# A change to a kernel

A Trainium2 kernel in raw Bass. Each change is traced through the code before it is run; then its result is given, and at the end why.

## The inputs

From the reference program:

~~~python
kernel_name = 'mk_decoder_postln_d1_seqx_r4_3c8a14'
~~~

The reference program's inputs, by name, type and shape:

~~~text
x: float32 [16, 128, 256]
ctx_1024: float32 [16, 128, 256]
L0_attn_wq: float32 [16, 256, 16]
L0_attn_bq: float32 [16, 1, 16]
L0_attn_wk: float32 [16, 256, 16]
L0_attn_bk: float32 [16, 1, 16]
L0_attn_wv: float32 [16, 256, 16]
L0_attn_bv: float32 [16, 1, 16]
L0_attn_wo: float32 [256, 256]
L0_attn_bo: float32 [256]
L0_xattn_w: float32 [256]
L0_xattn_u: float32 [256]
L0_ffn_Wg: float32 [8, 256]
L0_ffn_W1: float32 [8, 256, 1024]
L0_ffn_b1: float32 [8, 1024]
L0_ffn_W2: float32 [8, 1024, 256]
L0_ffn_b2: float32 [8, 256]
~~~

## The kernel

This version passes the check below. Parts that the changes do not touch are left out, as marked.

~~~python
import itertools
from contextlib import ExitStack
import concourse.bass as bass
from concourse import mybir
F32 = mybir.dt.float32
F32R = mybir.dt.float32r
F16 = mybir.dt.float16
BF16 = mybir.dt.bfloat16
ALU = mybir.AluOpType
ACT = mybir.ActivationFunctionType
AX_X = mybir.AxisListType.X
P = 128
EPS = 1e-5
def decoder_layer(nc, x, ctx_in, wq, wk, wv, wo, cols, bv, bo, wg, w1, b1, w2, b2, out):
    B, S, D = x.shape
    E, _, F = w1.shape
# ... lines 17 to 19 left out
    HC = H // C
    HQ = HC // 2
    FC = F // P
# ... lines 23 to 25 left out
    TOK = PAIR * S
    BOTH = 2 * TOK
    VW = DH + 1
    TWO = 2 * DH
    QUADS = PAIR * C * 2
    UNITS = PAIR * C
    PW = C * F // G
    assert S == P and C == 2 and DH == 16 and BOTH == 512 and NPAIR * PAIR == B
# ... lines 34 to 67 left out
    FIRST_ITEM = list(itertools.accumulate((len(line) for line in ITEMS), initial=0))
# ... lines 69 to 77 left out
    def places(p):
        if p == 0:
            return {}
        at = EARLY[p - 1] if p <= len(EARLY) else {s: FIRST_ITEM[JOIN[p]] + at for s, at in STEADY.items()}
        return {s: item for s, item in at.items() if p not in AHEAD or s not in (X, X_LOW, QK, V)}
    AT = [places(p) for p in range(NPAIR)]
    def steps(item):
        return [(p, s) for p in range(NPAIR) for s, at in AT[p].items() if at == item]
    with ExitStack() as ctx:
        def sb(name, shape, dt=F32):
            return ctx.enter_context(nc.sbuf_tensor(name, shape, dt))
# ... lines 89 to 94 stand in the diff
        ones = sb("ones", [P, S])
        proj_hi = sb("proj_hi", [P, 4, C, D], F32R)
        proj_lo = sb("proj_lo", [P, 4, C, D], F32R)
        bqk = sb("bqk", [P, 2, C])
        bq_scaled = sb("bq_scaled", [P, C])
        bv_all = sb("bv_all", [P, D])
        bo_all = sb("bo_all", [P, D])
        wu = sb("wu", [P, 2, C])
        decay = sb("decay", [P, 2, C])
        decay_row = sb("decay_row", [P, 2, C, S])
# ... lines 105 to 114 left out
        ctx_sb = sb("ctx_sb", [P, PAIR, D])
        x_bo = sb("x_bo", [P, PAIR, D])
        xt_hi = sb("xt_hi", [P, C, PAIR * S], F32R)
        xt_lo = sb("xt_lo", [P, C, PAIR * S], F32R)
        q_hi = sb("q_hi", [P, C, PAIR * S], F32R)
        q_lo = sb("q_lo", [P, C, PAIR * S], F32R)
        k_both = sb("k_both", [P, 2, C, PAIR * S])
        kd = sb("kd", [P, 2, C, 2, PAIR * S], F32R)
        v_all = sb("v_all", [P, PAIR, D])
# ... lines 124 to 130 stand in the diff
        p_hi = sb("p_hi", [P, 2, 2, HQ, S], F16)
        p_lo = sb("p_lo", [P, 2, 2, HQ, S], F16)
        inv_sum = sb("inv_sum", [P, UNITS, HC])
        att = sb("att", [P, PAIR, D])
        att_hi = sb("att_hi", [P, C, PAIR * S], F32R)
        att_lo = sb("att_lo", [P, C, PAIR * S], F32R)
        y1 = sb("y1", [P, PAIR, D])
        spare = sb("spare", [P, 1])
        stats = sb("stats", [P, PAIR, 6])
# ... lines 140 to 142 left out
        ctx_t = sb("ctx_t", [P, C, PAIR, S])
        exp_k = sb("exp_k", [P, C, PAIR, S])
        exp_uk = sb("exp_uk", [P, C, PAIR, S])
        inc_a = sb("inc_a", [P, C, PAIR, S])
        inc_b = sb("inc_b", [P, C, PAIR, S])
        mix_all = sb("mix", [P, C, PAIR, S])
# ... lines 149 to 176 left out
        down_two = ctx.enter_context(nc.psum_tensor("down_ps", [P, 2, 512], F32))
        bank_two = [ctx.enter_context(nc.psum_tensor(f"bank{i}", [P, 2, 512], F32)) for i in range(2)]
        up_ps = [up_two[:, i] for i in range(2)]
        down_ps = [down_two[:, i] for i in range(2)]
        bank = [bank_two[i // 2][:, i % 2] for i in range(4)]
# ... lines 182 to 197 left out
        def by_head(t):
            return t.rearrange("p (h t) -> p h t", h=HQ)
# ... lines 200 to 206 left out
        masks_made = sem("masks_made")
# ... lines 208 to 224 left out
        xt_ready = sem("xt_ready")
        q_ps = sem("q_ps")
        k_ps = sem("k_ps")
        v_ps = sem("v_ps")
        q_hi_ready = sem("q_hi_ready")
        q_ready = sem("q_ready")
        k_hi_ready = sem("k_hi_ready")
        k_rest_ready = sem("k_rest_ready")
        kd_ready = sem("kd_ready")
# ... lines 234 to 239 stand in the diff
        pt_hi_ready = sem("pt_hi_ready")
        pt_ready = sem("pt_ready")
        p_hi_ready = sem("p_hi_ready")
        p_lo_ready = sem("p_lo_ready")
        pt_loaded = [sem(f"pt_loaded{i}") for i in range(2)]
        pv_ps = sem("pv_ps")
        pv_summed = sem("pv_summed")
        inv_ready = sem("inv_ready")
        att_ready = sem("att_ready")
# ... lines 249 to 295 left out
        kept_loaded = [[sem(f"kept_loaded{i}_{q}") for q in range(G)] for i in range(2)]
        up_done = sem("up_done")
        gelu_done = sem("gelu_done")
        h_hi_ready = sem("h_hi_ready")
        h_ready = sem("h_ready")
        down_done = sem("down_done")
        added = sem("added")
        CONSTS = 7
        def first(p):
# ... lines 305 to 310 stand in the diff
            return p >= 2
        def ahead(p):
            return p in AHEAD
        def place_ahead(p):
            return AHEAD.index(p)
        def x_ahead(p):
            return h_all[:, place_ahead(p), :].rearrange("p (j d) -> p j d", j=PAIR)
        def xt(p):
            if ahead(p):
                return by_chunk(h_hi[:, place_ahead(p), :]), by_chunk(h_lo[:, place_ahead(p), :])
            return xt_hi[:], xt_lo[:]
        def rows_of(t, half):
            return t[:, half].rearrange("p i h t -> p (i h t)").bitcast(F32)
# ... lines 324 to 329 left out
        def ahead_bank(p, s):
            return {HEAD_X: up_ps[1], HEAD_K_0: (bank[3], up_ps[1])[place_ahead(p)], HEAD_K: (bank[3], up_ps[1])[place_ahead(p)], HEAD_Q: (bank[1], bank[3])[place_ahead(p)],
                    HEAD_V: (bank[2], up_ps[1])[place_ahead(p)]}[s]
        def turns(p):
            return UNITS * (p - 2)
        def head_banks(p):
            if second(p):
# ... lines 337 to 350 left out
        def back_bank(b, c):
            return by_chunk(bank[0])[:, c, :] if second(b) else bank[c][:, 0:TOK]
        def logits_bank(b):
            return bank[0] if first(b) else bank[2]
        def gate_banks(b):
            return (down_ps[1], down_ps[1]) if first(b) else (bank[1], bank[3]) if second(b) else (bank[0], bank[0])
        def score_banks(p, u):
            if first(p) and u == 1:
                return up_two, down_two
            if second(p) and u < 2:
                return bank_two[1], down_two
            return bank_two
        def by_tile_head(t, half=0):
            return t[:, :, half * 2 * S:(half + 1) * 2 * S].rearrange("p b (a t) -> p b a t", a=2)
        def half(p, u):
            return u // 3 if first(p) else u % 2
# ... lines 367 to 374 left out
        def _(sp):
# ... lines 376 to 403 left out
            def turn_probs(p, u):
                if u >= 2:
                    sp.wait_ge(pv_ps, QUADS * p + 2 * (u - 1))
                sp.wait_ge(p_hi_ready, turns(p) + u + 1)
                sp.dma_start_transpose(pt_hi[:, u % 2].rearrange("p i h t -> p (i h) t"),
                                       p_hi[:, u % 2].rearrange("p i h t -> p (i h t)")).then_inc(pt_loaded[u % 2], 16)
                sp.wait_ge(p_lo_ready, turns(p) + u + 1)
# ... lines 411 to 419 left out
            def load_heads(p):
                sp.wait_ge(heads_stored, 16 * 3 * len(AHEAD[1:]))
                for i in range(2):
                    sp.wait_ge(pt_loaded[i], 32 * (turns(p) // 2))
# ... lines 424 to 433 left out
            sp.dma_start(bv_all[:], bv.rearrange("(a d) -> a d", a=1).to_broadcast([P, D])).then_inc(bv_loaded, 16)
            for m in range(3):
                load_piece(m)
            sp.dma_start(bo_all[:], bo.rearrange("(a d) -> a d", a=1).to_broadcast([P, D])).then_inc(consts_loaded, 16)
# ... lines 438 to 458 left out
            for n in range(VISITS):
                for k in range(len(ITEMS[n])):
                    for p, s in steps(FIRST_ITEM[n] + k):
                        if s in TURN and by_dma(p):
# ... lines 463 to 470 left out
                    for p, s in steps(FIRST_ITEM[n] + k):
                        if s == X_BIAS and second(p):
                            load_x(p + 1)
                        if s == K_COPY and p > 1 and p + 1 < NPAIR:
# ... lines 475 to 485 left out
        def _(pe):
            def product(ps, hi, lo, rhs_hi, rhs_lo, first=True, last=True):
                nc.tensor.matmul(ps, hi, rhs_hi, start=first, stop=False)
                nc.tensor.matmul(ps, hi, rhs_lo, start=False, stop=False)
                return nc.tensor.matmul(ps, lo, rhs_hi, start=False, stop=last)
            def project(ps, which, c, x_hi, x_lo):
                for kc in range(C):
                    cols = slice(c * P, (c + 1) * P)
                    mm = product(ps, proj_hi[:, which, kc, cols], proj_lo[:, which, kc, cols],
                                 x_hi[:, kc, :], x_lo[:, kc, :], kc == 0, kc == C - 1)
                return mm
            def project_rows(ps, which, j, rows_hi, rows_lo):
                for kc in range(C):
                    rows = slice(j * S, (j + 1) * S)
                    mm = product(ps, rows_hi[:, kc, rows], rows_lo[:, kc, rows],
                                 proj_hi[:, which, kc, :], proj_lo[:, which, kc, :], kc == 0, kc == C - 1)
                return mm
            def turn(dst, src):
                for c in range(C):
                    for j in range(PAIR):
                        mm = nc.tensor.transpose(dst[:, c, j * S:(j + 1) * S], src[:, j, c * P:(c + 1) * P], ident[:])
                return mm
            def scores(p, u):
                c, j = divmod(u, PAIR)
                rows = slice(j * S, (j + 1) * S)
                if j == 0:
                    pe.wait_ge(kd_ready, C * p + c + 1)
                    pe.wait_ge(q_ready, C * p + (c + 1 if first(p) else C))
# ... lines 514 to 520 stand in the diff
                if first(p) and u == 1:
                    pe.wait_ge(k_rest_ready, C)
                    pe.wait_ge(q_ready, C)
                    pe.wait_ge(v_step, 1)
                if first(p) and u == 2:
                    pe.wait_ge(probs_ready, 2)
                for last, (q, k) in enumerate(((q_hi, 0), (q_hi, 1), (q_lo, 0))):
                    for r in range(HC // 2):
                        at = slice(r * TWO, (r + 1) * TWO)
                        mm = nc.tensor.matmul(by_tile_head(score_banks(p, u)[r // 2], half(p, u))[:, r % 2], q[at, c, rows],
# ... lines 531 to 536 stand in the diff
                if first(p) and u == 2:
                    pe.wait_ge(pt_ready, 4)
                if first(p) and u == 3:
                    pe.wait_ge(probs_ready, QUADS)
                if not first(p) and u % 2 == 0:
                    if direct(p):
                        pe.wait_ge(probs_ready, QUADS * p + 2 * u + 4)
                    else:
                        pe.wait_ge(shifted, QUADS * (p - DIRECT) + 2 * u + 4)
                if second(p) and u == 1:
                    pe.wait_ge(route_step, 1)
                for i in range(2):
                    g = 2 * u + i
                    pe.wait_ge(probs_ready, QUADS * p + (g + 1))
                    for h in range(HQ):
                        mm = nc.tensor.transpose(by_head(turned(p, u)[i])[:, h, :], probs[:, u % 2, i, h, :], ident[:])
                    mm.then_inc(pt_ps, 1)
            def weigh_values(p, u):
                c, j = divmod(u, PAIR)
                if u == 0:
                    pe.wait_ge(v_step, 5 * (p + 1))
# ... lines 558 to 564 stand in the diff
                    pe.wait_ge(pt_loaded[u % 2], 32 * ((turns(p) + u) // 2 + 1))
                for i in range(2):
                    if not by_dma(p):
                        pe.wait_ge(pt_ready, QUADS * p + (2 * u + i + 1))
                    for h in range(HQ):
                        slot = i * HQ + h
                        ps = value_bank(p, u)[:, slot * 3 * VW:(slot + 1) * 3 * VW]
                        head = c * HC + i * HQ + h
                        hi, lo = pt_hi[:, u % 2, i, h, :], pt_lo[:, u % 2, i, h, :]
                        nc.tensor.matmul(ps, hi, v_cat[:, j, head, :], start=True, stop=False, skip_group_check=True)
                        mm = nc.tensor.matmul(ps[:, 0:2 * VW], lo, v_cat[:, j, head, 0:2 * VW], start=False, stop=True,
                                              skip_group_check=True)
                    mm.then_inc(pv_ps, 1)
            def go_ahead(p, s):
                a = place_ahead(p)
                ps = ahead_bank(p, s)
                if s == HEAD_X:
# ... lines 582 to 588 left out
                if s == HEAD_K_0:
# ... lines 590 to 593 left out
                if s == HEAD_K:
                    project(by_chunk(ps)[:, 1, :], 1, 1, *xt(p)).then_inc(head_ps, 1)
                if s == HEAD_Q:
# ... lines 597 to 601 left out
                    project(by_chunk(ps)[:, 1, :], 0, 1, *xt(p)).then_inc(head_ps, 1)
                if s == HEAD_V:
                    if a == 0:
                        pe.wait_ge(att_t_ready, 1)
                    else:
                        pe.wait_ge(head_laid, 3 + 1)
                    project_rows(by_tile(ps)[:, 0, :], 2, 0, *xt(p))
                    project_rows(by_tile(ps)[:, 1, :], 2, 1, *xt(p)).then_inc(head_ps, 1)
            def attend(p, s):
# ... lines 611 to 616 stand in the diff
                        pe.wait_ge(att_ready, 1)
                    if p > 1:
                        pe.wait_ge(y1_sum, p)
                    turn(by_chunk(x_ps), x_in).then_inc(xt_ps, 1)
                if s == QK:
                    if p > 1:
                        pe.wait_ge(ctx_t_ready, p)
                    if p > 2:
                        pe.wait_ge(route_step, 5 * (p - 1) + 1)
# ... lines 626 to 631 left out
                if s == V:
# ... lines 633 to 636 left out
                if s == SCORES[0]:
                    if second(p):
# ... lines 639 to 645 left out
                for u in range(UNITS):
                    if s == SCORES[u]:
                        scores(p, u)
                    if s == TURN[u] and not by_dma(p):
# ... lines 650 to 667 left out
                if s == BACK:
                    pe.wait_ge(mix_ready, p + 1)
                    for j in range(PAIR):
                        for c in range(C):
                            mm = nc.tensor.transpose(by_tile(bank[0])[:, j, c * P:(c + 1) * P], mix[:, c, j, :], ident[:])
                    mm.then_inc(x2_ps, 1)
            def route(b, part):
                if part == 0:
# ... lines 676 to 678 left out
                    for c in range(C):
                        for t in range(PAIR):
                            mm = nc.tensor.transpose(back_bank(b, c)[:, t * S:(t + 1) * S], x2_all[:, b % 2, t, c * P:(c + 1) * P], ident[:])
                        mm.then_inc(x2t_ps, 1)
                if part == 1:
# ... lines 684 to 686 left out
                        pe.wait_ge(k_rest_ready, C * (b + 2))
                    pe.wait_ge(x2t_ready, C * (b + 1))
                    for t in range(PAIR):
                        rows = slice(t * S, (t + 1) * S)
                        ps = logits_bank(b)[:, t * 2 * E:(t + 1) * 2 * E]
                        for kc in range(C):
                            nc.tensor.matmul(ps, x2t_hi[:, kc, b % 3, rows], wg_both[:, kc].rearrange("p k e -> p (k e)"),
                                             start=kc == 0, stop=False, skip_group_check=True)
                            mm = nc.tensor.matmul(ps[:, 0:E], x2t_lo[:, kc, b % 3, rows], wg_both[:, kc, 0, :],
# ... lines 696 to 702 stand in the diff
                        mm = nc.tensor.transpose(gate_banks(b)[0][0:3 * E, t * S:(t + 1) * S],
                                                 gate_all[:, t].rearrange("p k e -> p (k e)").bitcast(F32), ident[:])
                    mm.then_inc(gate_t_ps, 1)
                if part == 5:
                    pe.wait_ge(gate_t_ready, b + 1)
                    if first(b):
                        pe.wait_ge(dve_setup, DVE_SETUP)
                    for t in range(PAIR):
                        mm = nc.tensor.matmul(by_tile(gate_banks(b)[1])[:, t, :], gate_t[:, t * S:(t + 1) * S], b2_all[:], start=True, stop=True)
                    mm.then_inc(b2_ps, 1)
            def tokens(t, kc, n):
                at = [p % 3 for p in ring(n)]
                if len(at) == 1:
                    return t[:, kc, at[0], :]
                return t[:, kc, at[0]:at[1] + 1:at[1] - at[0], :]
# ... lines 718 to 722 left out
            def up(n, u):
# ... lines 724 to 736 left out
                if units(n) == FC:
                    cols = slice(u * P, (u + 1) * P)
                    for kc in range(C):
                        mm = product(up_ps[unit % 2].rearrange("p (a t) -> p a t", a=2), w1h[:, kc, cols], w1l[:, kc, cols],
                                     tokens(x2t_hi, kc, n), tokens(x2t_lo, kc, n), kc == 0, kc == C - 1)
                else:
                    for k in range(2):
                        cols = slice((2 * u + k) * P, (2 * u + k + 1) * P)
                        if unit == 0:
# ... lines 746 to 749 left out
                            pe.wait_ge(x2t_ready, C)
                            for kc in range(C):
                                mm = nc.tensor.matmul(ps, w1h[:, kc, cols], tokens(x2t_lo, kc, n), start=False, stop=kc == C - 1)
                        for kc in range(0 if unit == 0 else C):
                            mm = product(up_ps[unit % 2][:, k * TOK:(k + 1) * TOK], w1h[:, kc, cols], w1l[:, kc, cols],
                                         tokens(x2t_hi, kc, n), tokens(x2t_lo, kc, n), kc == 0, kc == C - 1)
                mm.then_inc(up_done, 1)
            def down(n, u):
                unit = FIRST_UNIT[n] + u
                weights(n, 1, u * G // units(n))
                pe.wait_ge(h_ready, unit + 1)
                pairs = len(active(n))
                if n == 1 and u == 0:
                    pe.wait_ge(x2_biased, 1)
                for k in range(2 // pairs):
                    c = u if pairs == 2 else 2 * u + k
                    for a in sorted(range(pairs), key=lambda a: freed(n, a)):
                        if c == 0 and freed(n, a):
                            pe.wait_ge(added, freed(n, a))
                        for j in range(PAIR):
                            cols = slice((k + a) * TOK + j * S, (k + a) * TOK + (j + 1) * S)
                            ps = by_tile(down_ps[down_banks(n)[a]])[:, j, :]
                            hi, lo = h_hi[:, unit % HALF, cols], h_lo[:, unit % HALF, cols]
                            nc.tensor.matmul(ps, hi, w2h[:, c, :], start=c == 0 and j == 0, stop=False, skip_group_check=True)
                            nc.tensor.matmul(ps, hi, w2l[:, c, :], start=False, stop=False, skip_group_check=True)
                            mm = nc.tensor.matmul(ps, lo, w2h[:, c, :], start=False, stop=c == FC - 1 and j == PAIR - 1,
                                                  skip_group_check=True)
                mm.then_inc(down_done, 1)
            def idle_ones(times):
                for _ in range(times):
                    nc.tensor.matmul(bank[1][:, 0:S], ones[:], ones[:], start=True, stop=True)
            def idle_products(ps, times):
                for _ in range(times):
                    nc.tensor.matmul(ps, proj_hi[:, 0, 0, 0:P], proj_hi[:, 0].rearrange("p c d -> p (c d)"), start=True, stop=True)
# ... lines 784 to 789 stand in the diff
                    route(p, ROUTE.index(s))
                if (p, s) == (0, X):
                    idle_ones(3)
                if (p, s) == (0, V):
                    idle_products(bank[3], 3)
                if (p, s) == (0, W_3):
                    idle_products(bank[3], 4)
                if (p, s) == (0, CTX):
                    idle_products(bank[3], 2)
# ... lines 799 to 811 left out
        def _(act):
# ... lines 813 to 819 left out
            def copy_k(p, c):
                head_or(p, k_ps, chunk_done(p, c))
                nc.scalar.activation(k_both[:, 0, c, :].bitcast(F32R), k_chunk(p, c), ACT.Identity, bias=bqk[:, 1, c:c + 1]).then_inc(k_hi_ready, 1)
            def copy_q(p, c):
                head_or(p, q_ps, chunk_done(p, c))
                nc.scalar.activation(q_hi[:, c, :], q_chunk(p, c), ACT.Identity, bias=bq_scaled[:, c:c + 1]).then_inc(q_hi_ready, 1)
            def attend(p, s):
                x_ps = ahead_bank(p, HEAD_X) if ahead(p) else head_banks(p)[0]
                if s in (X, HEAD_X):
                    act.wait_ge(xt_ps, p + 1)
                    nc.scalar.activation(xt(p)[0], by_chunk(x_ps), ACT.Copy).then_inc(xt_hi_ready, 1)
                if s in HEAD:
                    act.wait_ge(head_ps, 3 * place_ahead(p) + HEAD.index(s) + 1)
                    nc.scalar.activation(laid_by(p, HEAD.index(s)), ahead_bank(p, s), ACT.Copy).then_inc(head_laid, 1)
                for c in range(C):
                    if s == K_COPY:
                        copy_k(p, c)
                    if s == Q_COPY or s == K_COPY and first(p):
                        copy_q(p, c)
                    if s == DIAGONAL[c] and second(p):
                        act.wait_ge(k_rest_ready, C * (p + 1))
                        for a in range(2):
                            i = nc.scalar.activation(kd[:, :, c, a, :], k_both[:, :, c, :], ACT.Copy, scale=parity[:, a:a + 1])
                        i.then_inc(kd_ready, 1)
                for u in range(UNITS):
# ... lines 845 to 857 stand in the diff
                            nc.scalar.activation(probs[:, u % 2, i], probs[:, u % 2, i], ACT.Exp).then_inc(probs_ready, 1)
                    if s == TURN[u] and by_dma(p):
                        for i in range(2):
                            act.wait_ge(probs_ready, QUADS * p + (2 * u + i + 1))
                        if turns(p) + u > 1:
                            act.wait_ge(pt_loaded[u % 2], 32 * ((turns(p) + u) // 2))
                        nc.scalar.activation(p_hi[:, u % 2], probs[:, u % 2], ACT.Copy).then_inc(p_hi_ready, 1)
                    if s == TURN[u] and not by_dma(p):
                        for i in range(2):
                            g = 2 * u + i
                            act.wait_ge(pt_ps, QUADS * p + (g + 1))
                            if u > 1:
                                act.wait_ge(pv_ps, QUADS * p + (g - 3))
                            nc.scalar.activation(pt_hi[:, u % 2, i], by_head(turned(p, u)[i]), ACT.Copy).then_inc(pt_hi_ready, 1)
                if s == ATT:
                    act.wait_ge(att_t_ps, p + 1)
                    nc.scalar.activation(att_hi[:], by_chunk(bank[2]), ACT.Copy).then_inc(att_hi_ready, 1)
                if s == CTX:
                    act.wait_ge(ctx_t_ps, p + 1)
                    nc.scalar.activation(ctx_t[:], by_cjt(bank[1]), ACT.Copy).then_inc(ctx_t_ready, 1)
                if s == XEXP:
                    act.wait_ge(y1t_ps, p + 1)
                    k = by_cjt(bank[0])
                    nc.scalar.activation(inc_b[:, :, :, 2:S], k[:, :, :, 1:S - 1], ACT.Exp, scale=-1.0).then_inc(exp_minus_ready, 1)
                    nc.scalar.activation(exp_k[:], k, ACT.Exp).then_inc(exp_k_ready, 1)
                    for c in range(C):
                        a = nc.scalar.activation(exp_uk[:, c], k[:, c], ACT.Exp, bias=wu[:, 1, c:c + 1])
                    a.then_inc(exps_ready, 1)
            def route(b, part):
                if part == 0:
                    if second(b):
                        act.wait_ge(x2t_ps, C * (b + 1))
                        nc.scalar.activation(x2t_hi[:, :, b % 3, :], by_chunk(bank[0]), ACT.Copy).then_inc(x2t_hi_ready, C)
                    for c in range(0 if second(b) else C):
                        act.wait_ge(x2t_ps, C * b + (c + 1))
                        nc.scalar.activation(x2t_hi[:, c, b % 3, :], bank[c][:, 0:TOK], ACT.Copy).then_inc(x2t_hi_ready, 1)
                if part == 3:
                    act.wait_ge(route_step, 5 * b + 3)
                    nc.scalar.activation(route_exps[:], logits[:], ACT.Exp).then_inc(route_exp, 1)
                if part == 4:
                    act.wait_ge(gate_t_ps, b + 1)
                    nc.scalar.activation(gate_t[:], gate_banks(b)[0][0:3 * E, 0:TOK], ACT.Copy).then_inc(gate_t_ready, 1)
            def hidden_hi(n, u):
# ... lines 901 to 904 left out
                nc.scalar.activation(h_hi[:, unit % HALF, :], h_all[:, unit % HALL, :], ACT.Copy).then_inc(h_hi_ready, 1)
            def hidden(n, u):
# ... lines 907 to 910 left out
                for k in range(FC // units(n)):
                    col, wide = e * FC + u * FC // units(n) + k, BOTH * units(n) // FC
                    a = nc.scalar.activation(h_all[:, unit % HALL, k * wide:(k + 1) * wide],
                                             up_ps[unit % 2][:, k * wide:(k + 1) * wide],
                                             ACT.Gelu_apprx_tanh, bias=b1_all[:, col:col + 1])
                a.then_inc(gelu_done, 1)
            def split_hi(n, i, q):
                m = sequence(n, i, q)
                act.wait_ge(raw_loaded[m % RAW], 16 * (m // RAW + 1))
                if i == 1 and n > 0:
                    act.wait_ge(down_done, last_reader(n - 1, q) + 1)
                if 0 < n < E:
                    act.wait_ge(kept[i][q], 16 * 2 * n)
                nc.scalar.activation(piece((w1_hi, w2_hi)[i], i, q), raw(m, i), ACT.Copy)\
                    .then_inc((w1_hi_ready, w2_hi_ready)[i], 1)
# ... lines 926 to 931 stand in the diff
                split_projection(i)
            act.wait_ge(cols_loaded, 16 * 2)
            nc.scalar.activation(bq_scaled[:], bqk[:, 0, :], ACT.Copy, scale=DH ** -0.5).then_inc(act_setup, 1)
            act.wait_ge(act_setup, 1)
            for p, s in FIRST_ACT:
                if (p, s) == (3, HEAD_Q):
                    nc.scalar.activation(spare[:], ones[:, 0:1], ACT.Gelu_apprx_tanh)
                attend(p, s)
                if first(p) and s == V:
                    nc.scalar.activation(decay[:, 0, :], wu[:, 0, :], ACT.Exp, scale=-1.0)
                    nc.scalar.activation(decay[:, 1, :], wu[:, 0, :], ACT.Exp).then_inc(decay_ready, 1)
                    act.wait_ge(decay_ready, 1)
                    act.wait_ge(dve_setup, 1)
                    for i in range(2):
                        for c in range(C):
                            a = nc.scalar.activation(decay_row[:, i, c, :], ones[:], ACT.Copy, scale=decay[:, i, c:c + 1])
                    a.then_inc(decay_rows, 1)
                    for i, q in FIRST_SPLIT[(0, V)]:
                        split_hi(0, i, q)
                    act.wait_ge(consts_loaded, 16 * CONSTS)
                    nc.scalar.activation(b2_hi[:], b2_raw[:], ACT.Copy).then_inc(act_setup, 1)
                    nc.scalar.activation(wg_both[:, :, 0, :], wg_raw[:], ACT.Copy).then_inc(act_setup, 1)
                if s != V:
# ... lines 955 to 983 left out
        def _(dve):
# ... lines 985 to 1001 left out
            def rest(dst, src, bias, hi):
                return nc.vector.scalar_tensor_tensor(out=dst, in0=src, scalar=bias, in1=hi.bitcast(F32), op0=ALU.add, op1=ALU.subtract)
# ... lines 1004 to 1009 left out
            def diagonal(p, c):
                dve.wait_ge(k_rest_ready, C * p + c + 1)
                for a in range(2):
                    i = nc.vector.tensor_scalar(kd[:, :, c, a, :], k_both[:, :, c, :], parity[:, a:a + 1], None, ALU.mult)
# ... lines 1014 to 1020 left out
            def attend(p, s):
                x_ps, _, _, v_bank = head_banks(p)
                if ahead(p):
                    x_ps, v_bank = ahead_bank(p, HEAD_X), landing(2)
                if s in (X_LOW, HEAD_X):
                    dve.wait_ge(xt_hi_ready, p + 1)
                    low(xt(p)[1], by_chunk(x_ps), xt(p)[0]).then_inc(xt_ready, 1)
                for c in range(C):
                    if s == (K_LOW if not first(p) else (K_LOW, K_LOW_1)[c]):
                        low_k(p, c)
                    if s == (Q_LOW if not first(p) else (Q_LOW, Q_LOW_1)[c]):
                        low_q(p, c)
                    if s == DIAGONAL[c] and not second(p):
# ... lines 1034 to 1046 left out
                for u in range(UNITS):
                    c, j = divmod(u, PAIR)
                    if s == SHIFT[u]:
                        for i in range(2):
                            g = 2 * u + i
                            dve.wait_ge(scores_ps, QUADS * p + (g + 1 if first(p) and u < 2 else 4 * (u // 2) + 4))
                            nc.vector.tensor_reduce(neg_max[:, g, :].rearrange("p (b a) -> p b a", b=2),
                                                    by_tile_head(score_banks(p, u)[i], half(p, u)), AX_X, ALU.max, negate=True).then_inc(max_ready, 1)
                        for i in range(0 if direct(p) else 2):
                            g = 2 * u + i
                            dve.wait_ge(max_ready, QUADS * p + (g + 1))
                            if u >= 2 and not by_dma(p):
                                dve.wait_ge(pt_ps, QUADS * p + (g - 3))
                            if u >= 2 and by_dma(p):
# ... lines 1061 to 1067 stand in the diff
                        nc.vector.tensor_tensor(p_lo[:, u % 2], probs[:, u % 2], p_hi[:, u % 2], ALU.subtract).then_inc(p_lo_ready, 1)
                    if s == TURN[u] and not by_dma(p):
                        for i in range(2):
                            g = 2 * u + i
                            dve.wait_ge(pt_hi_ready, QUADS * p + (g + 1))
                            nc.vector.tensor_tensor(pt_lo[:, u % 2, i], by_head(turned(p, u)[i]), pt_hi[:, u % 2, i], ALU.subtract)\
                                .then_inc(pt_ready, 1)
                    if s == VALUES[u]:
                        dve.wait_ge(pv_ps, QUADS * p + (2 * u + 2))
                        parts = value_bank(p, u)[:, 0:HC * 3 * VW].rearrange("p (h k e) -> p h e k", h=HC, k=3)
                        rows = pv_sum[:, u % 2]
                        nc.vector.tensor_reduce(rows, parts, AX_X, ALU.add).then_inc(pv_summed, 1)
                        dve.wait_ge(pv_summed, UNITS * p + (u + 1))
                        nc.vector.reciprocal(inv_sum[:, u, :], rows[:, :, DH]).then_inc(inv_ready, 1)
                        dve.wait_ge(inv_ready, UNITS * p + (u + 1))
                        nc.vector.tensor_tensor(att[:, j, c * P:(c + 1) * P].rearrange("p (h e) -> p h e", h=HC), rows[:, :, 0:DH],
                                                inv_sum[:, u, :].rearrange("p (h a) -> p h a", a=1).to_broadcast([P, HC, DH]),
# ... lines 1085 to 1097 left out
                if s == RECUR[0]:
# ... lines 1099 to 1107 left out
                    nc.vector.tensor_tensor(flat, flat, ramp[:].rearrange("p (a t) -> p a t", a=1).to_broadcast([P, C * PAIR, S]),
                                            ALU.add).then_inc(xa_step, 1)
                if s == RECUR[1]:
                    dve.wait_ge(exp_k_ready, p + 1)
                    nc.vector.tensor_tensor(inc_a[:, :, :, 2:S], exp_k[:, :, :, 1:S - 1], ctx_t[:, :, :, 1:S - 1],
# ... lines 1113 to 1129 left out
            def over_experts(v):
                return v[:].rearrange("p (t a) -> p t a", a=1).to_broadcast([P, PAIR, E])
            def route(b, part):
                if part == 0:
                    if second(b):
                        dve.wait_ge(x2t_hi_ready, C * (b + 1))
                        low(x2t_lo[:, :, b % 3, :], by_chunk(bank[0]), x2t_hi[:, :, b % 3, :]).then_inc(x2t_ready, C)
                    for c in range(0 if second(b) else C):
# ... lines 1138 to 1208 left out
            dve.wait_ge(masks_made, MASKS)
# ... lines 1210 to 1215 left out
            for p, s in FIRST_DVE:
                attend(p, s)
                if first(p) and s == SETUP_AT:
                    dve.wait_ge(act_setup, 3)
                    dve.wait_ge(masks_made, MASKS + 2)
# ... lines 1221 to 1251 left out
        def _(pool):
# ... lines 1253 to 1259 left out
            def attend(p, s):
                if s == X_BIAS:
# ... lines 1262 to 1269 left out
                if s == V_SPLIT:
                    if second(p):
# ... lines 1272 to 1289 left out
            nc.gpsimd.memset(ident[:], 0.0).then_inc(masks_made, 1)
            nc.gpsimd.memset(head_mask[:], 1.0).then_inc(masks_made, 1)
            nc.gpsimd.memset(power[:], -0.5)
            nc.gpsimd.memset(eps_row[:], EPS).then_inc(masks_made, 1)
            pool.wait_ge(masks_made, 3)
            nc.gpsimd.affine_select(out=ident[:], in_=ident[:], compare_op=ALU.not_equal, fill=1.0,
                                    base=0, pattern=[[-1, P]], channel_multiplier=1).then_inc(masks_made, 1)
            nc.gpsimd.affine_select(out=head_mask[:], in_=head_mask[:], compare_op=ALU.is_ge, fill=0.0,
                                    base=0, pattern=[[-DH, HC]], channel_multiplier=1).then_inc(masks_made, 1)
            pool.wait_ge(masks_made, 5)
            nc.gpsimd.affine_select(out=head_mask[:], in_=head_mask[:], compare_op=ALU.is_ge, fill=0.0,
                                    base=DH - 1, pattern=[[DH, HC]], channel_multiplier=-1).then_inc(masks_made, 1)
            nc.gpsimd.memset(third[:], 1.0).then_inc(masks_made, 1)
            pool.wait_ge(masks_made, 7)
            nc.gpsimd.affine_select(out=third[:], in_=third[:], compare_op=ALU.is_ge, fill=0.0,
                                    base=-2 * E, pattern=[[0, 2]], channel_multiplier=1).then_inc(masks_made, 1)
# ... lines 1306 to 1309 left out
                    split_lo(0, i, q)
            for n in range(VISITS):
                for k in range(len(ITEMS[n])):
                    for _, left in ended(FIRST_ITEM[n] + k - 1):
                        for p in left:
                            finish(p)
                    for p, s in steps(FIRST_ITEM[n] + k):
                        attend(p, s)
            finish(NPAIR - 1)
# ... lines 1319 to 1325 stand in the diff
RECUR = (REC_0, REC_1, REC_2, REC_3)
HEAD = (HEAD_K, HEAD_Q, HEAD_V)
BY_TABLE = (E_0, E_1, E_2, E_3, XEXP, R_GATE)
ROUTE = (R_TURN, R_LOGITS, R_MAX, R_GATE, R_GATE_T, R_BIAS)
JOIN = (0, 5, 9, 13, 17, 21, 25, 29)
STEADY = {X: -66, X_LOW: -65, X_BIAS: -65, QK: -63, K_COPY: -63, Q_COPY: -63, K_LOW: -62, DIAG_0: -62, Q_LOW: -61, V: -60,
          V_ADD: -59, V_SPLIT: -58, S_0: -57, M_0: -57, S_1: -57, M_1: -57, DIAG_1: -53, E_0: -52, E_1: -52, T_0: -50, T_1: -48,
          S_2: -43, S_3: -43, M_2: -42, M_3: -41, E_2: -38, E_3: -38, T_2: -36, W_0: -36, W_1: -35, T_3: -34, W_2: -30, W_3: -27,
# ... lines 1334 to 1344 stand in the diff
HALL, HALF, RAW = 3, 4, 12
NORM3_AFTER, STORE_AFTER = 3, 5
FIRST_PIECES = [(0, 0, 0), (0, 0, 1), (0, 0, 2), (0, 0, 3), (0, 1, 0), (0, 1, 1), (0, 1, 2)]
FREE_FIRST = {0: [(0, 1, 3)], 1: [(1, 0, 0)], 2: [(1, 0, 1)], 3: [(1, 0, 2)]}
FREE = [[{0: [(0, 0, 3)], 1: [(1, 0, 0)], 2: [(0, 1, 0)], 3: [(0, 1, 1)], 4: [(1, 0, 1)], 5: [(0, 1, 2)], 6: [(1, 0, 2)],
          7: [(0, 1, 3)]},
         {0: [(0, 0, 3)], 2: [(0, 1, 0)], 3: [(0, 1, 1)], 4: [(1, 0, 0)], 5: [(0, 1, 2)], 7: [(0, 1, 3)], 8: [(1, 0, 1)],
          11: [(1, 1, 0)], 12: [(1, 0, 2)], 15: [(1, 1, 1)], 16: [(1, 0, 3)]}],
# ... lines 1353 to 1363 stand in the diff
             + [(0, W_3), (1, X_LOW), (2, HEAD_X), (0, ATT), (0, WO), (3, HEAD_X), (0, NORM1), (1, K_LOW), (0, REC_0), (0, REC_1), (0, REC_2), (0, REC_3), (1, V_ADD),
                (0, BACK), (1, Q_LOW), (0, NORM2), (0, R_TURN), (1, M_0), (1, M_1)])
FIRST_POOL = [(0, V_SPLIT), (0, X_BIAS), (0, WO), (0, BACK), (1, V_SPLIT)]
FIRST_ROUTE = {0: [1], 1: [2], 3: [3], 8: [4], 10: [5]}
FIRST_SPLIT = {(0, V): [(0, 0), (0, 1), (0, 2)], (0, E_1): [(0, 3), (1, 0)], (0, CTX): [(1, 1), (1, 2)]}
# ... lines 1369 to 1375 stand in the diff
DVE_SETUP = 4
def kernel(**inputs):
    import numpy as _np
    import concourse.bacc as _bacc
    from concourse.bass_utils import run_bass_kernel_spmd as _run
    a = {k.replace("L0_", ""): _np.asarray(v) for k, v in inputs.items()}
    D = a["x"].shape[2]
    E, F = a["ffn_b1"].shape
    by_in = lambda w: w.transpose(1, 0, 2).reshape(D, D)
# ... lines 1385 to 1402 left out
~~~

## The check

Each version is built for the chip and then run in the instruction-level simulator with its race detector on. The run must end, and the outputs must be finite and agree with the reference within bounds. A version can fail by a data race, a semaphore race, a deadlock, NaN or inf, wrong values, a read of memory that it has not written, or a refusal by the build. The simulator fills memory that was never written with NaN and refuses most reads of bytes that still belong to an earlier tile.

## Change 1, to the kernel above

~~~diff
--- before.py
+++ after.py
@@ -89,6 +89,7 @@
         def sem(name):
             return ctx.enter_context(nc.semaphore(name))
         ident = sb("ident", [P, P])
+        ident_r = sb("ident_r", [P, P], F32R)
         head_mask = sb("head_mask", [P, HC])
         parity = sb("parity", [P, 2])
         ramp = sb("ramp", [P, S])
@@ -124,7 +125,7 @@
         v_cat = sb("v_cat", [P, PAIR, H, 3 * VW], BF16)
         v_hi, v_mid, v_lo = (v_cat[:, :, :, i * VW:(i + 1) * VW] for i in range(3))
         pv_sum = sb("pv_sum", [P, 2, HC, VW])
-        neg_max = sb("neg_max", [P, QUADS, HQ])
+        neg_max = sb("neg_max", [P, QUADS, HQ], F32R)
         probs = sb("probs", [P, 2, 2, HQ, S])
         pt_hi = sb("pt_hi", [P, 2, 2, HQ, S], F16)
         pt_lo = sb("pt_lo", [P, 2, 2, HQ, S], F16)
@@ -234,6 +235,8 @@
         v_step = sem("v_step")
         scores_ps = sem("scores_ps")
         max_ready = sem("max_ready")
+        ident_ready = sem("ident_ready")
+        level_ps = sem("level_ps")
         shifted = sem("shifted")
         probs_ready = sem("probs_ready")
         pt_ps = sem("pt_ps")
@@ -305,6 +308,14 @@
             return p == 0
         def direct(p):
             return p < DIRECT
+        def level_units(p, s):
+            if first(p):
+                return ((0,), (1,), (2, 3))[s - LEVEL_0]
+            return ((0, 1), (), (2, 3))[s - LEVEL_0]
+        def levelled(p, u, i):
+            if first(p) and u < 2:
+                return 2 * u + i + 1
+            return 4 * (u // 2) + 2 * i + 2
         def second(p):
             return p == 1
         def by_dma(p):
@@ -514,7 +525,10 @@
                 if u == 2 and second(p):
                     pe.wait_ge(att_ready, UNITS * p + 2)
                 if u == 2 and by_dma(p):
-                    pe.wait_ge(shifted, QUADS * (p - DIRECT) + 4)
+                    if direct(p):
+                        pe.wait_ge(probs_ready, QUADS * p + 4)
+                    else:
+                        pe.wait_ge(shifted, QUADS * (p - DIRECT) + 4)
                 if u == 2 and not first(p):
                     if second(p - 1):
                         pe.wait_ge(x2_biased, p)
@@ -531,6 +545,17 @@
                                               kd[at, k, c, :, rows], start=last == 0, stop=last == 2)
                         if last == 2 and r % 2:
                             mm.then_inc(scores_ps, 1)
+            def level(p, s):
+                taken = level_units(p, s)
+                for i in range(2):
+                    for u in taken:
+                        g = 2 * u + i
+                        pe.wait_ge(max_ready, QUADS * p + 2 * taken[-1] + i + 1)
+                        for b in range(2):
+                            mm = nc.tensor.matmul(by_tile_head(score_banks(p, u)[i], half(p, u))[:, b], ident_r[:],
+                                                  neg_max[:, g, 2 * b:2 * b + 2].rearrange("p (a o) -> p a o", o=1).to_broadcast([P, 2, S]),
+                                                  start=False, stop=True, skip_group_check=True)
+                        mm.then_inc(level_ps, 1)
             def turn_probs(p, u):
                 if first(p) and u == 0:
                     pe.wait_ge(probs_ready, 4)
@@ -558,7 +583,9 @@
                 if first(p) and u >= 2:
                     pe.wait_ge(probs_ready, QUADS)
                 if by_dma(p):
-                    if u == 0:
+                    if u == 0 and direct(p):
+                        pe.wait_ge(probs_ready, QUADS * (p + 1))
+                    if u == 0 and not direct(p):
                         pe.wait_ge(shifted, QUADS * (p - DIRECT + 1))
                     if u >= 2:
                         pe.wait_ge(att_ready, UNITS * p + (u - 1))
@@ -611,6 +638,8 @@
                 x_ps, k_bank, q_bank, v_bank = head_banks(p)
                 if s in (HEAD_X, HEAD_K_0) + HEAD:
                     go_ahead(p, s)
+                if s in (LEVEL_0, LEVEL_1, LEVEL_2):
+                    level(p, s)
                 if s == X:
                     pe.wait_ge(x_loaded, 16 * (p + 1))
                     if second(p):
@@ -696,7 +725,9 @@
                                                   start=False, stop=kc == C - 1, skip_group_check=True)
                     mm.then_inc(logits_ps, 1)
                 if part == 4:
-                    if second(b):
+                    if second(b) and direct(b + 1):
+                        pe.wait_ge(probs_ready, QUADS * (b + 1) + 4)
+                    if second(b) and not direct(b + 1):
                         pe.wait_ge(shifted, QUADS * (b + 1 - DIRECT) + 4)
                     pe.wait_ge(gate_all_ready, b + 1)
                     for t in range(PAIR):
@@ -784,6 +815,7 @@
             pe.wait_ge(dve_setup, 1)
             idle_ones(6)
             pe.wait_ge(masks_made, MASKS)
+            pe.wait_ge(ident_ready, 1)
             for p, s in FIRST_PE:
                 attend(p, s)
                 if s in ROUTE:
@@ -845,13 +877,13 @@
                     if s == EXPS[u] and direct(p):
                         for i in range(2):
                             g = 2 * u + i
-                            act.wait_ge(max_ready, QUADS * p + g + (1 if u % 2 or first(p) and u == 0 else 3))
-                            if u >= 2:
+                            act.wait_ge(level_ps, QUADS * p + levelled(p, u, i))
+                            if u >= 2 and by_dma(p):
+                                act.wait_ge(p_lo_ready, turns(p) + u - 1)
+                            if u >= 2 and not by_dma(p):
                                 act.wait_ge(pt_ps, QUADS * p + (g - 3))
-                            for h in range(HQ):
-                                a = nc.scalar.activation(probs[:, u % 2, i, h, :], by_tile_head(score_banks(p, u)[i], half(p, u))[:, h // 2, h % 2],
-                                                         ACT.Exp, bias=neg_max[:, g, h:h + 1])
-                            a.then_inc(probs_ready, 1)
+                            nc.scalar.activation(probs[:, u % 2, i].rearrange("p (b a) t -> p b a t", b=2),
+                                                 by_tile_head(score_banks(p, u)[i], half(p, u)), ACT.Exp).then_inc(probs_ready, 1)
                     if s == EXPS[u] and not direct(p):
                         for i in range(2):
                             act.wait_ge(shifted, QUADS * (p - DIRECT) + (2 * u + i + 1))
@@ -926,6 +958,8 @@
             def split_projection(i):
                 act.wait_ge(proj_loaded[i], 16)
                 nc.scalar.activation(proj_hi[:, i], projections[:, i], ACT.Copy, scale=PROJ_SCALE[i]).then_inc(proj_hi_ready, 1)
+            act.wait_ge(masks_made, 4)
+            nc.scalar.activation(ident_r[:], ident[:], ACT.Copy).then_inc(ident_ready, 1)
             split_projection(PROJECTIONS[0])
             attend(0, X)
             for i in PROJECTIONS[1:]:
@@ -1061,7 +1095,7 @@
                                 dve.wait_ge(p_lo_ready, turns(p) + u - 1)
                             nc.vector.tensor_tensor(probs[:, u % 2, i].rearrange("p (b a) t -> p b a t", b=2),
                                                     by_tile_head(score_banks(p, u)[i], half(p, u)),
-                                                    neg_max[:, g, :].rearrange("p (b a o) -> p b a o", b=2, o=1).to_broadcast([P, 2, 2, S]),
+                                                    neg_max[:, g, :].bitcast(F32).rearrange("p (b a o) -> p b a o", b=2, o=1).to_broadcast([P, 2, 2, S]),
                                                     ALU.add).then_inc(shifted, 1)
                     if s == TURN[u] and by_dma(p):
                         dve.wait_ge(p_hi_ready, turns(p) + u + 1)
@@ -1319,7 +1353,7 @@
 (X, X_LOW, X_BIAS, QK, K_COPY, Q_COPY, K_LOW, Q_LOW, DIAG_0, DIAG_1, V, V_ADD, V_SPLIT,
  S_0, S_1, S_2, S_3, M_0, M_1, M_2, M_3, E_0, E_1, E_2, E_3, T_0, T_1, T_2, T_3, W_0, W_1, W_2, W_3,
  ATT, CTX, WO, NORM1, Y1, XEXP, REC_0, REC_1, REC_2, REC_3, BACK, NORM2,
- R_TURN, R_LOGITS, R_MAX, R_GATE, R_GATE_T, R_BIAS, K_LOW_1, Q_LOW_1, HEAD_X, HEAD_K_0, HEAD_K, HEAD_Q, HEAD_V) = range(58)
+ R_TURN, R_LOGITS, R_MAX, R_GATE, R_GATE_T, R_BIAS, K_LOW_1, Q_LOW_1, HEAD_X, HEAD_K_0, HEAD_K, HEAD_Q, HEAD_V, LEVEL_0, LEVEL_1, LEVEL_2) = range(61)
 DIAGONAL = (DIAG_0, DIAG_1)
 SCORES, SHIFT = (S_0, S_1, S_2, S_3), (M_0, M_1, M_2, M_3)
 EXPS, TURN, VALUES = (E_0, E_1, E_2, E_3), (T_0, T_1, T_2, T_3), (W_0, W_1, W_2, W_3)
@@ -1334,11 +1368,11 @@
           ATT: -24, CTX: -23, WO: -21, NORM1: -19, Y1: -18, XEXP: -18, REC_0: -18, REC_1: -16, REC_2: -14, REC_3: -13,
           BACK: -9, NORM2: -7, R_TURN: -5, R_LOGITS: -3, R_MAX: -2, R_GATE: 0, R_GATE_T: 3, R_BIAS: 5}
 EARLY = [
-    {E_0: 3, E_1: 3, X_BIAS: 6, T_0: 7, T_1: 8, W_0: 10, W_1: 11, S_2: 13, M_2: 13, S_3: 13, M_3: 13, E_2: 15, E_3: 15, T_2: 17, T_3: 18, W_2: 20, W_3: 21,
+    {LEVEL_0: 1, E_0: 3, E_1: 3, X_BIAS: 6, T_0: 7, T_1: 8, W_0: 10, W_1: 11, S_2: 13, M_2: 13, S_3: 13, M_3: 13, LEVEL_2: 14, E_2: 15, E_3: 15, T_2: 17, T_3: 18, W_2: 20, W_3: 21,
      ATT: 22, CTX: 22, WO: 23, NORM1: 25, Y1: 26, XEXP: 26, REC_0: 27, REC_1: 28, REC_2: 29, REC_3: 29, BACK: 31, NORM2: 32, R_TURN: 34,
      R_LOGITS: 36, R_MAX: 37, R_GATE: 41, R_GATE_T: 45, R_BIAS: 47},
     {X: 25, X_LOW: 26, X_BIAS: 27, QK: 29, K_COPY: 29, Q_COPY: 29, K_LOW: 30, Q_LOW: 32, DIAG_0: 33, V: 32, V_ADD: 35, V_SPLIT: 36,
-     S_0: 38, M_0: 38, S_1: 38, M_1: 38, DIAG_1: 40, E_0: 41, E_1: 41, T_0: 43, T_1: 45, S_2: 49, M_2: 49, S_3: 49, M_3: 50, W_0: 54, E_2: 54, E_3: 54, W_1: 55, T_2: 56,
+     S_0: 38, M_0: 38, S_1: 38, M_1: 38, LEVEL_0: 39, DIAG_1: 40, E_0: 41, E_1: 41, T_0: 43, T_1: 45, S_2: 49, M_2: 49, S_3: 49, M_3: 50, LEVEL_2: 51, E_2: 54, E_3: 54, W_0: 56, W_1: 57, T_2: 56,
      T_3: 58, W_2: 62, W_3: 65, ATT: 68, CTX: 69, WO: 71, NORM1: 73, Y1: 76, XEXP: 76, REC_0: 76, REC_1: 77, REC_2: 79,
      REC_3: 80, BACK: 84, NORM2: 85, R_TURN: 87, R_LOGITS: 89, R_MAX: 90, R_GATE: 91, R_GATE_T: 95, R_BIAS: 97}]
 LAG = 3
@@ -1353,11 +1387,11 @@
         [{1: [(1, 0, 0)], 2: [(0, 1, 2)], 3: [(1, 0, 1)], 5: [(1, 0, 2)], 6: [(0, 1, 3)]},
          {2: [(0, 1, 2)], 3: [(1, 0, 0)], 6: [(0, 1, 3)], 7: [(1, 0, 1)], 10: [(1, 1, 0)], 11: [(1, 0, 2)], 14: [(1, 1, 1)],
           15: [(1, 0, 3)]}]]
-FIRST_PE = ([(0, s) for s in (X, QK, V, S_0, S_1, S_2, S_3, T_0, T_1, W_0, T_2, W_1, T_3, W_2)]
+FIRST_PE = ([(0, s) for s in (X, QK, V, S_0, S_1, LEVEL_0, LEVEL_1, S_2, S_3, T_0, T_1, LEVEL_2, W_0, W_1, T_2, T_3, W_2)]
             + [(1, X), (0, W_3), (2, HEAD_X), (0, ATT), (0, CTX), (3, HEAD_X), (0, WO), (1, QK), (2, HEAD_K_0), (0, Y1), (1, V),
                (2, HEAD_K), (2, HEAD_Q), (2, HEAD_V), (3, HEAD_K_0), (3, HEAD_K), (0, BACK), (3, HEAD_Q), (3, HEAD_V), (1, S_0),
                (0, R_TURN), (1, S_1)])
-FIRST_ACT = ([(0, s) for s in (K_COPY, V, E_0, E_1, T_0, E_2, T_1, E_3, T_2, T_3)]
+FIRST_ACT = ([(0, s) for s in (K_COPY, V, E_0, E_1, T_0, T_1, E_2, E_3, T_2, T_3)]
              + [(1, X), (2, HEAD_X), (0, ATT), (0, CTX), (3, HEAD_X), (1, K_COPY), (0, XEXP), (1, Q_COPY), (1, DIAG_0), (1, DIAG_1),
                 (2, HEAD_K), (2, HEAD_Q), (2, HEAD_V), (3, HEAD_K), (3, HEAD_Q), (3, HEAD_V), (0, R_TURN)])
 FIRST_DVE = ([(0, s) for s in (K_LOW, DIAG_0, Q_LOW, K_LOW_1, Q_LOW_1, DIAG_1, V_ADD, M_0, M_1, M_2, M_3, T_0, T_1, W_0, W_1, T_2, T_3, W_2)]
@@ -1369,7 +1403,7 @@
 FIRST_SPLIT_LOW = {(0, X_BIAS): [(0, 0), (0, 1), (0, 2), (0, 3), (1, 0), (1, 1), (1, 2)]}
 SETUP_AT = ATT
 AHEAD = (2, 3)
-DIRECT = 1
+DIRECT = 3
 PROJECTIONS = (1, 0, 2, 3)
 PROJ_SCALE = (0.25, 1.0, 1.0, 1.0)
 MASKS = 6
~~~

### Trace

1. The diff, hunk by hunk.
 - New SBUF `ident_r` [128,128] F32R (512 B per partition).
 - `neg_max` changes from F32 to F32R, same size.
 - New semaphores `ident_ready` and `level_ps`.
 - New helpers `level_units` and `levelled`.
 - `scores`, `weigh_values` and `route` part 4 wait on `probs_ready` instead of `shifted` for direct pairs.
 - New PE routine `level`: a matmul of `ident_r` with broadcast `neg_max` onto the score banks, `start=False`.
 - `attend` on PE dispatches LEVEL_0 to LEVEL_2, and PE waits `ident_ready` once.
 - The ACT Exp becomes one activation per (u,i) without bias, waiting on `level_ps`.
 - ACT makes `ident_r` after `masks_made` reaches 4.
 - The DVE shift reads `neg_max` through a bitcast.
 - The step names grow to 61; EARLY, FIRST_PE and FIRST_ACT change; DIRECT goes from 1 to 3.

2. Constants. `PAIR*S = TOK` and `BOTH = 2*TOK = 512` with S=128 give PAIR=2. With C=2, UNITS=4 and QUADS=8. With DH=16, `HC = H // C` is 8 per 128-wide chunk, so HQ=4. Direct pairs are now p=0,1,2. `by_dma` is `p >= 2`, so p=2 is both direct and by_dma. Pairs 3 and up shift on DVE with base `QUADS * (p - 3)`, so the first `shifted` target is 1 and no count is skipped.

3. Is every direct pair given its levels? p=0 has LEVEL_0, 1, 2 in FIRST_PE with units (0), (1), (2,3). p=1 reads EARLY[0]: LEVEL_0 at item 1, LEVEL_2 at 14. p=2 reads EARLY[1]: 39 and 51. Units are (0,1) and (2,3). Each pair makes 8 increments of `level_ps`, matching `QUADS * p`. This closes.

4. Who writes `ident_r` and `neg_max`? ACT executes `act.wait_ge(masks_made, 4)`. On Pool, three memsets increment to 3, Pool waits for 3, and the next increment is the `affine_select` on `ident`; the one on `head_mask` follows in the same queue, which the Trainium skill's PSUM page calls strict FIFO. PE waits `ident_ready` 1 before FIRST_PE. `neg_max` is written by the DVE `tensor_reduce` with `max_ready`, and `level` waits `QUADS * p + 2 * taken[-1] + i + 1`. For p=0 LEVEL_2 these are 7 and 8; for p=1 LEVEL_0 they are 11 and 12. The written bytes precede the reads.

5. Does the new order deadlock at p=0? PE runs S_0, S_1, LEVEL_0 (max_ready 1, 2), LEVEL_1 (3, 4), then S_2, which waits `probs_ready` 2. ACT E_0 needs `level_ps` 1 and 2, already issued. DVE M_2 waits `scores_ps` 8, from S_3. PE T_0 waits `probs_ready` 4, from E_1. LEVEL_2 needs M_3, which precedes DVE T_0. W_0 and W_1 need `pt_ready` up to 4, given by DVE T_0 and T_1. E_2 waits `pt_ps` 1, 2 and `level_ps` 6, 8. T_3 waits `probs_ready` 8, from E_3. No cycle appears in the printed lines. The banks of `turned` and `value_bank` are left out.

6. p=2. S_2 at item 49 waits `probs_ready` 20, given by E_1 at 41. R_GATE_T of p=1 (item 45) waits the same 20. E_2 waits `p_lo_ready` `turns(2) + 1 = 1`, from DVE T_0 at 43; that subtract follows `p_hi`, so both readers of `probs[:, 0]` have finished. W_0 at 56 waits `probs_ready` 24, from E_3 at 54. This closes.

7. Can a level write collide with a reader of the same bank? Units 0 and 1 of p=1 share banks by halves. `levelled(1, 0, 0)` is 2, so E_0 with i=0 starts only after both units' i=0 levels; i=1 waits for 4, and those levels touch other banks. DVE maxima of both units at that i are finished through `taken[-1]`. For p=0, unit 1 sits in `up_two, down_two`, apart from unit 0. No conflict is found.

8. Is the operand form legal? The output `by_tile_head(...)[:, b]` is [128,2,128], 256 columns in one bank. Moving is [128,2,128] with inner step 0, F32R, beside F32R stationary. `ident_r` is written as F32R by ACT, and `neg_max` as F32R by DVE. The rounding shifts a row's numerator and denominator alike. The Trainium skill does not say that a zero step is refused for this form.

9. Does `start=False` find the written-bits set? This is the new dependence: formerly nothing accumulated onto scores after a unit was finished. `scores` issues `start=last == 0` for each r, into bank b = r%2 of `score_banks(p, u)[r // 2]`, columns `half(p, u)`. The Trainium skill's PSUM page states that such a matmul clears the bits, though not the data, of the whole 2 KiB bank on the quadrants written, and that a later matmul without the flag overwrites where the bit is clear.

10. Trip for p=0, units 2 and 3. `half` gives 2//3=0 and 3//3=1; both use `bank_two`. S_2 writes columns 0:256 of all four banks and sets their bits. S_3 starts in the same four banks with start=True at columns 256:512; all 128 partitions are output, so all quadrants are covered. Bits of columns 0:256 become clear, and the later S_3 matmuls set bits only on 256:512. PE order is S_2, S_3, T_0, T_1, LEVEL_2, with no restoring of those bits in `scores` or `level`.

11. LEVEL_2 with i=0, u=2 then writes columns 0:256 with `start=False`. The bits are clear, so the product `ident_r.T @ neg_max` replaces the scores: every key column holds -max. Unit 3 adds correctly. E_2 reads `exp(-max)`, constant along keys, so unit 2's attention is uniform after `inv_sum`. It stays finite for ordinary scores.

12. The same at p=1: S_0 and S_1 both use `bank_two[1], down_two`, halves 0 and 1, then LEVEL_0 takes (0,1); unit 0 is overwritten. Units (2,3) of p=1, and both couples of p=2, repeat it. Unaffected are p=0 units 0 and 1, since S_1 uses other banks and S_2 follows both levels. `down` shows the contrast: it sets `start=c == 0 and j == 0` only once per bank.

13. The fault lies in PE program order, so it occurs on every schedule. No race, hang or certain refusal was found ahead of it; the remaining uncertainty is a build rule on the broadcast F32R operand. About half the chunk-and-item units in three pairs lose their softmax weighting, which carries through the residual, the norms and the routing. The forecast is finite wrong values.

Verdict before the run: it gives wrong values (chance of passing: 6 in 100).

### Result

The version failed with a data race.

~~~text
PsumBankConflict: PSUM bank conflict (core 0): Activation READ(down_ps) and the earlier PE WRITE(down_ps) both use PSUM bank 2, partitions 0-31, and nothing orders them: the earlier instruction is PE instruction #481 and engine Activation is only synchronized with PE instructions through #458.
Prior Instruction I-1991 :  PE Matmult out=[dt.float32@down_ps_set+256:[[1024, 128], [1, 256]]] in=[dt.float32r@w2_lo_set+256:[[2048, 128], [1, 256]], dt.float32r@h_hi_set+384:[[2048, 128], [1, 128]]] start_tensor_calc=False stop_tensor_calc=False tile_size=(128, 128) tile_position=(0, 0) 
Current Instruction I-9529 : ACT Activation wait:S[level_ps]>=12 out=[dt.float32@probs_set+512:[[2048, 128], [1, 512]]] in=[dt.float32@down_ps_set:[[1024, 128], [512, 2], [1, 256]], 0, 1, 0] func=ActivationFunctionType.Exp  update:S[probs_ready]++1
~~~

## Trying a fix

ACT's Exp waiting `level_ps` >= 12 is pair 1, u=0, i=1 (8 + 4), reading `down_ps`. PE #481 writes `w2_lo` by `h_hi` at 384, so k=1, j=1 of `down(0, 0)`. #458 belongs to ACT's synchronization. `down(0, 0)` waits only for its weights and `h_ready`. Before, DVE's shifts of pair 1 in FIRST_DVE preceded its work for `h_ready`; DIRECT = 3 gives that read to ACT, where nothing holds `down` back. PE needs all four Exps of units 0 and 1: `probs_ready` QUADS + 4, before the first `down`; this also covers `gate_banks(0)`, later in PE order. Steps 9 to 12 hold as well: the half-1 unit's start clears the half-0 unit's bits before `level`. Only half 0 may start a bank; half 1 then finds clear bits and overwrites, as in `down`.

~~~diff
--- before.py
+++ after.py
@@ -543,5 +543,6 @@
                         at = slice(r * TWO, (r + 1) * TWO)
                         mm = nc.tensor.matmul(by_tile_head(score_banks(p, u)[r // 2], half(p, u))[:, r % 2], q[at, c, rows],
-                                              kd[at, k, c, :, rows], start=last == 0, stop=last == 2)
+                                              kd[at, k, c, :, rows], start=last == 0 and half(p, u) == 0, stop=last == 2,
+                                              skip_group_check=True)
                         if last == 2 and r % 2:
                             mm.then_inc(scores_ps, 1)
@@ -790,4 +791,6 @@
                 weights(n, 1, u * G // units(n))
                 pe.wait_ge(h_ready, unit + 1)
+                if n == 0 and u == 0:
+                    pe.wait_ge(probs_ready, QUADS + 4)
                 pairs = len(active(n))
                 if n == 1 and u == 0:
~~~

The wait puts every Exp read of pair 1's first couple before `down` writes. It should not hang: the levels stand at item 1, and 481 - 458 = 23 fits twelve matmuls of an `up` plus eleven of `down(0, 0)`, so `up(0, 3)` likely precedes it. No printed PE write enters a score bank between its two units, so the levels then add to both halves. The remaining risk is a left-out reuse of a bank that leaned on DVE order. Chance of passing: 77 in 100.

The patched version passed the check.

The run confirms the two hunks together; neither was tested alone, and the patched version was not run on a chip. The wait cures the conflict: `probs_ready` reaches 12 with the `i` = 1 Exp of unit 1, the last Exp of pair 1 that reads `down_two`. The new start flag also reaches pairs that are not direct, where no level follows and nothing needed it. What produces `h_ready`, where `up(0, 3)` stands, and that the writes to `gate_banks(0)` come later in PE order than `down(0, 0)`, were guesses at left-out lines.

## Why change 1 failed

The deciding rule is in the Trainium skill's PSUM page: a TensorE write and a ScalarE read of one bank and quadrant must be ordered. Before the change, pair 1's scores left PSUM through the DVE shift, and Exp worked on `probs` in SBUF. DVE's queue order likely protected `down`; the lines that raise `h_ready` are left out. A chip could be harmed: where the two accesses overlap, a collision error and wrong reads; where `down` comes first, it overwrites unread scores.

The second fault needs no run to be read from the code. By the same page, a start clears the written-bits of the whole bank on the quadrants written, and a matmul without it overwrites where the bit is clear. Before the change nothing was added to a unit's scores once they were finished, so the cleared bits did no harm.

The trace in hindsight. Step 7 went wrong: "Can a level write collide with a reader of the same bank?" It looked at the level writes and the DVE maxima, and never at who writes the bank after the Exp. `down_ps = [down_two[:, i] for i in range(2)]`, `return bank_two[1], down_two`, E_0 at item 3 and the waits printed in `down` would have shown that the next owner of `down_two` has no printed wait on that Exp. Step 12 quoted `down` but never asked when it runs. Step 13's "No race" fell with this.

Steps 9 to 12 found a real second fault. It is in five units: 2 of pair 0, 0 and 2 of pairs 1 and 2. The failing run was stopped by the bank conflict and compared no outputs, so no result shows this fault. The patched version lacks it through `start=last == 0 and half(p, u) == 0`, and its run does not test that line apart from the wait.

Step 4 closed on FIFO queue order, which does not hold the Q7 cores together; its result holds because each Q7 core finishes its share of the `ident` select before its share of the `head_mask` one.

To carry over. When a change moves a PSUM read of a bank to another engine or to another step, list the next access to that bank and quadrant by any other engine, under every view name, and find the wait, or the chain of waits and queue order, that holds it behind the new reader.
